# A change to a kernel

A Trainium2 kernel in raw Bass. Each change is traced through the code before it is run; then its result is given, and at the end why.

## The inputs

From the reference program:

~~~python
kernel_name = 'mk_cond_resid_d4_seqx_r8_7f607d'
~~~

The reference program's inputs, by name, type and shape:

~~~text
x: float32 [128, 32, 128]
itok_B_0_2: int32 [128]
itok_Sx32_0_1023: int32 [32, 32]
condB_uprev: float32 [128]
itok_B_0_7: int32 [128]
itok_B_0_15: int32 [128]
mask_SxS_bk0: bool [32, 32]
mask_Sx32_bk1: bool [32, 32]
L0_cond_W1: float32 [128, 32]
L0_cond_b1: float32 [32]
L0_cond_v: float32 [32]
L1_cond_Wq: float32 [128, 128]
L1_cond_bq: float32 [128]
L1_cond_Wk: float32 [128, 128]
L1_cond_bk: float32 [128]
L1_cond_Wv: float32 [128, 128]
L1_cond_bv: float32 [128]
L1_cond_Wo: float32 [128, 128]
L1_cond_bo: float32 [128]
L2_cond_wi: float32 [512, 128]
L2_cond_wo: float32 [128, 512]
L2_cond_common_wi_a: float32 [16, 128]
L2_cond_common_wi_b: float32 [512, 16]
L2_cond_common_wo_a: float32 [16, 512]
L2_cond_common_wo_b: float32 [128, 16]
L2_cond_experts_wi_a: float32 [8, 16, 128]
L2_cond_experts_wi_b: float32 [8, 512, 16]
L2_cond_experts_wo_a: float32 [8, 16, 512]
L2_cond_experts_wo_b: float32 [8, 128, 16]
L3_cond_fc1_w: float32 [512, 128]
L3_cond_fc1_b: float32 [512]
L3_cond_fc2_w: float32 [96, 512]
L3_cond_fc2_b: float32 [96]
L3_cond_experts_w: float32 [16, 32, 512]
L3_cond_experts_b: float32 [16, 32]
~~~

## The kernel

This version passes the check below. Parts that the changes do not touch are left out, as marked.

~~~python
from contextlib import ExitStack
import concourse.bass as bass
from concourse import mybir
F32 = mybir.dt.float32
F32R = mybir.dt.float32r
I32 = mybir.dt.int32
U8 = mybir.dt.uint8
ALU = mybir.AluOpType
ACT = mybir.ActivationFunctionType
AX = mybir.AxisListType
P = 128
B = 128
S = 32
D = 128
Q4 = P // S
G = 4
TOK = G * P
NBLK = B * S // TOK
ROWS = G * Q4
TILES = B // Q4
A0 = 32
TH = 3
H = 16
DH = D // H
HG = 4
H4 = H // HG
F = 512
FC = F // P
RANK = 16
E2 = 8
E3 = 16
PART = 32
SHARED = D - PART
SCALE = DH ** -0.5
NEG = -1e30
LAM_MAX, LAM_RATE, ALPHA = 10.0, 5.0, 2.0
I_TYPE, I_E2, I_E3, I_IDX, I_END = 0, 32, 160, 288, 320
C_SIGN, C_IOTA, C_U, C_HEAD, C_BQ, C_BK, C_FC1B, C_E2, C_E3, C_BO, C_BV, C_B1, C_V, C_IDENT, C_END = (
    0, 32, 64, 96, 100, 104, 108, 112, 113, 114, 115, 116, 117, 117 + P, 117 + 2 * P)
A_W1, A_Q, A_K, A_V, A_O, A_END = 0, 96, 96 + D, 96 + 2 * D, 96 + 3 * D, 96 + 4 * D
# ... lines 41 to 46 stand in the diff
            return ctx.enter_context(nc.sbuf_tensor(name, shape, dt))
        def bank(name):
            return ctx.enter_context(nc.psum_tensor(name, [P, 512], F32))
        def sem(name):
            return ctx.enter_context(nc.semaphore(name))
        ints_s = sb("ints_s", [P, I_END], I32)
        bools_s = sb("bools_s", [P, 2 * S // 4], I32)
        cols_s = sb("cols_s", [P, C_END])
# ... lines 55 to 70 stand in the diff
        idxm = sb("idxm", [P, S])
        mk = sb("mk", [P, 2 * S])
        ctab = sb("ctab", [P, S])
        ltab = sb("ltab", [P, S])
        ztab = sb("ztab", [P, S])
# ... lines 76 to 81 left out
        oh2 = sb("oh2", [P, B])
        oh3 = sb("oh3", [E3 + 1, B])
        e3i = sb("e3i", [P, B], I32)
        fbias = sb("fbias", [D, B])
        bo_eff = sb("bo_eff", [D, 1])
        spare = sb("spare", [P, 1])
        xT, xN = sb("xT", [D, TOK]), sb("xN", [P, G, D])
# ... lines 89 to 94 left out
        x1T = sb("x1T", [D, TOK])
        bqk = sb("bqk", [P, 2])
        qT = sb("qT", [P, TOK])
        kb = sb("kb", [P, H4, TOK])
        vb = sb("vb", [P, G, H, Q4, DH + 1])
        sc = sb("sc", [P, 2, H, S])
        rmax = sb("rmax", [P, 2, H])
        ex = sb("ex", [P, 2, H, S])
        pt = sb("pt", [P, 2, H, S])
        rc = sb("rc", [P, 2, G, Q4])
        on = sb("on", [P, G, Q4, HG, DH])
# ... lines 106 to 119 stand in the diff
        pA0, pA1, pS0, pS1, pV, pB0, pB1, pB2 = (
            bank(n) for n in ("pA0", "pA1", "pS0", "pS1", "pV", "pB0", "pB1", "pB2"))
        pS = [pS0, pS1]
        GIN = [pB1, pB2, pS0, pS1]
        ld_small, ld_attn, ld_ffn, ld_rw = sem("ld_small"), sem("ld_attn"), sem("ld_ffn"), sem("ld_rw")
        ld_xT, ld_xN, st_out = sem("ld_xT"), sem("ld_xN"), sem("st_out")
        prep = sem("prep")
        w_high, w_low = sem("w_high"), sem("w_low")
        bias_sb = sem("bias_sb")
        prep_act, prep_pe, prep_pool = sem("prep_act"), sem("prep_pe"), sem("prep_pool")
        tables, vblk_sb = sem("tables"), sem("vblk_sb")
        h_ps, th_sb, s_ps = sem("h_ps"), sem("th_sb"), sem("s_ps")
        l0_step, l0_exp, pool_ps, x1_sb = sem("l0_step"), sem("l0_exp"), sem("pool_ps"), sem("x1_sb")
        q_ps, k_ps, v_ps = sem("q_ps"), sem("k_ps"), sem("v_ps")
        bqk_sb, q_sb, k_sb, v_sb = sem("bqk_sb"), sem("q_sb"), sem("k_sb"), sem("v_sb")
        sc_begun, sc_ps, sc_sb, mx_sb = sem("sc_begun"), sem("sc_ps"), sem("sc_sb"), sem("mx_sb")
        sub_sb, ex_sb, pt_sb, pv_ps = sem("sub_sb"), sem("ex_sb"), sem("pt_sb"), sem("pv_ps")
# ... lines 137 to 145 stand in the diff
        def at(eng, s, value):
            if isinstance(value, int) and value <= 0:
                return
            eng.wait_ge(s, value)
        N_SMALL, N_ATTN, N_FFN, N_RW = 5, 2, 2, 1 + FC
        PREP_VEC = [0]
        def bias_steps(first, last):
            n = last - first
            def by_token(x):
                return x[:, :].unsqueeze(1).to_broadcast([P, n, S])
            def by_tile(x):
                return x[:, first:last].unsqueeze(2).to_broadcast([P, n, S])
            b, t = bias[:, first:last, :], btmp[:, first:last, :]
            return ((b, by_token(ltab), by_tile(sparse), ALU.mult),
                    (t, by_token(ntab), by_tile(dense), ALU.mult), (b, b, t, ALU.add))
        block = ctx.enter_context(nc.Block())
        @block.sync
        def _(sp):
            sp.dma_start(ints_s[:, :], ints).then_inc(ld_small, 16)
            sp.dma_start(bools_s[:, :], bools).then_inc(ld_small, 16)
            sp.dma_start(cols_s[:, :], cols).then_inc(ld_small, 16)
            for a, b in ((0, TH * A0), (TH * A0, P)):
                sp.dma_start(scorer_s[a:b, :], cols[0:b - a, C_B1:C_V + 1]).then_inc(ld_small, 16)
            def load_xT(i):
                at(sp, x1_sb, i)
                sp.dma_start(xT[:, :], xt[i]).then_inc(ld_xT, 16)
            def load_xN(i):
                at(sp, pool_ps, i)
                sp.dma_start(xN[:, :, :], xn[i]).then_inc(ld_xN, 16)
# ... lines 175 to 177 left out
            def store(i):
                at(sp, res_sb, i + 1)
                sp.dma_start(out[i], o_s[:, :, :]).then_inc(st_out, 16)
            sp.sem_inc(st_out, 16)
            load_xT(0)
            for dst, src in ((attn_s, attn_w), (rank_s, rank_w)):
                sp.dma_start(dst[:, :], src).then_inc(ld_attn, 16)
            load_xN(0)
            for a, b in ((0, W_I), (W_I, W_END)):
                sp.dma_start(ffn_s[:, a:b], ffn_w[:, a:b]).then_inc(ld_ffn, 16)
            load_x(1)
            sp.dma_start(e3t_s[:, :, :, :], e3t).then_inc(ld_rw, 16)
            for c in range(FC):
# ... lines 191 to 200 stand in the diff
        @block.gpsimd
        def _(pool):
            pool.memset(vblk[:, :], 0.0).then_inc(vblk_sb, 1)
            pool.memset(poolP[:, :, :], 0.0).then_inc(prep_pool, 1)
            pool.memset(vb[:, :, :, :, :], 0.0).then_inc(prep_pool, 1)
            pool.wait_ge(prep_pool, 2)
            for q in range(Q4):
# ... lines 208 to 210 left out
            for q in range(Q4):
                k = slice(S * q, S * q + S)
                pool.tensor_copy(vblk[k, k], scorer_s[k, 1:2].to_broadcast([S, S])).then_inc(vblk_sb, 1)
            pool.wait_ge(vblk_sb, 1 + Q4)
            def subtract_max(i, g):
                at(pool, mx_sb, G * i + g + 1)
                pool.tensor_tensor(sc[:, g % 2, :, :], sc[:, g % 2, :, :],
                                   rmax[:, g % 2, :].unsqueeze(2).to_broadcast([P, H, S]),
                                   ALU.subtract).then_inc(sub_sb, 1)
            def biased_x3(i):
                at(pool, x3_sb, 2 * i + 1)
                at(pool, x3t_ps, i)
                pool.tensor_tensor(x3b[:, :].rearrange("p (r s) -> p r s", s=S),
                                   x3T[:, :].rearrange("p (r s) -> p r s", s=S),
                                   fbias[:, bass.ds(ROWS * i, ROWS)].unsqueeze(2).to_broadcast([P, ROWS, S]),
                                   ALU.add).then_inc(x3b_sb, 1)
            def expert_weights(i, part):
                if part == 0:
                    at(pool, fin_ps, i + 1)
                for r in range(Q4 * part, Q4 * part + Q4):
                    e = pool.value_load(e3i[0:1, bass.ds(ROWS * i + r, 1)], min_val=0, max_val=E3 - 1)
# ... lines 232 to 241 stand in the diff
                k = slice(S * hg, S * hg + S)
# ... lines 243 to 255 stand in the diff
            pool.tensor_tensor(*of_dense).then_inc(bias_sb, 1)
            pool.wait_ge(bias_sb, 2)
# ... lines 258 to 263 stand in the diff
                    pool.wait_ge(ld_rw, 16 * N_RW)
                subtract_max(n, 0)
                subtract_max(n, 1)
                expert_weights(n - 1, 0)
                subtract_max(n, 2)
                expert_weights(n - 1, 1)
                subtract_max(n, 3)
                expert_weights(n - 1, 2)
                expert_weights(n - 1, 3)
                biased_x3(n - 1)
# ... lines 274 to 279 stand in the diff
        @block.scalar
        def _(act):
            act.wait_ge(ld_small, 16 * N_SMALL)
            act.activation(lam[:, :], cols_s[:, C_U:C_U + TILES], ACT.Exp, scale=-LAM_RATE).then_inc(prep_act, 1)
            def tanh(i):
# ... lines 285 to 293 left out
            def values(i):
                at(act, v_ps, i + 1)
                for q in range(Q4):
                    part = slice(S * q, S * q + S)
                    act.activation(vb[part, :, :, q, 0:DH].rearrange("p g h d -> p (g h) d"),
                                   pV[part, :].rearrange("p (n d) -> p n d", d=DH), ACT.Copy).then_inc(v_sb, 1)
            def exps(i, g):
                t = G * i + g
                at(act, sub_sb, t + 1)
                at(act, pt_sb, t - 1)
# ... lines 304 to 320 stand in the diff
            act.wait_ge(prep_pool, 2 + Q4)
# ... lines 322 to 340 stand in the diff
                if next_block:
                    tanh(n + 1)
                if last is not None:
                    token_major(last)
                if next_block:
                    l0_exps(n + 1)
                exps(n, 0)
                values(n)
                exps(n, 1)
                relu(n - 1, 0)
                relu(n - 1, 1)
                exps(n, 2)
                relu(n - 1, 2)
# ... lines 354 to 359 stand in the diff
            step_of(1, None)
            with act.Fori(2, NBLK - 1) as n:
                step_of(n, n - 2)
            step_of(NBLK - 1, NBLK - 3, False)
# ... lines 364 to 369 stand in the diff
        @block.tensor
        def _(pe):
            mm = pe.matmul
            def scorer_in(i):
                at(pe, ld_xT, 16 * (i + 1))
                at(pe, x2_sb, i - 1)
                rows = xT[:, :].rearrange("p (g q s) -> p g q s", g=G, q=Q4)
                for q in range(Q4):
                    last = mm(pV[S * q:S * q + S, 0:P], w1_s[:, 0:A0], rows[:, :, q, :], start=True, stop=True)
                last.then_inc(h_ps, 1)
            def scorer_out(i):
                at(pe, th_sb, i + 1)
                at(pe, q_sb, i)
                mm(pA1[:, 0:P], vblk[:, :], th[:, :], start=True, stop=True).then_inc(s_ps, 1)
            def pooling(i):
# ... lines 385 to 387 left out
                for g in range(G):
                    last = mm(pA0[:, P * g:P * g + P], xN[:, g, :], poolP[:, g, :], start=True, stop=True)
                last.then_inc(pool_ps, 1)
            def project(i, ps, w, done):
                at(pe, x1_sb, i + 1)
                mm(ps[:, :], w[:, :], x1T[:, :], start=True, stop=True).then_inc(done, 1)
# ... lines 394 to 397 left out
            def values(i):
                at(pe, th_sb, min(i + 2, NBLK) if isinstance(i, int) else i + 2)
                for g in range(G):
                    last = mm(pV[:, P * g:P * g + P], x1T[:, P * g:P * g + P], wv_s[:, :], start=True, stop=True)
                last.then_inc(v_ps, 1)
            def by_head(ps):
                return ps[:, :].rearrange("p (h g t) -> p h g t", h=H4, g=G)
            def scores(i, pair):
                if pair == 0:
                    at(pe, q_sb, i + 1)
                    at(pe, k_sb, i + 1)
                    at(pe, g_sb, FC * (i - 1))
                at(pe, sc_sb, HG * i + 2 * pair)
                pe.sem_inc(sc_begun, 1)
                last = [None, None]
                for g in range(G):
                    for q in range(Q4):
                        row = slice(P * g + S * q, P * g + S * q + S)
                        for u in range(2):
                            k = slice(S * (2 * pair + u), S * (2 * pair + u) + S)
                            last[u] = mm(by_head(pS[u])[S * q:S * q + S, :, g, :], qT[k, row], kb[k, :, row],
# ... lines 419 to 421 left out
            def weigh(i, hg):
                at(pe, pt_sb, HG * i + hg + 1)
                if hg == 0:
                    at(pe, v_sb, Q4 * (i + 1))
                if hg == 2:
                    at(pe, on_sb, HG * i + 2)
                w = Q4 * (DH + 1)
                for g in range(G):
                    for h4 in range(H4):
                        at_col = (hg % 2) * G * w + g * w
                        last = mm(pV[S * h4:S * h4 + S, at_col:at_col + w], pt[:, hg % 2, G * h4 + g, :],
                                  vb[:, g, H4 * hg + h4, :, :], start=True, stop=True)
                last.then_inc(pv_ps, 1)
            def attn_out(i):
                at(pe, o_sb, i + 1)
                mm(pV[:, :], wo_s[:, :], oT[:, :, :], start=True, stop=True).then_inc(wo_ps, 1)
            def parts3(ps, w, x, start, stop, low=None):
                mm(ps, w[0], x[0], start=start, stop=False)
                mm(ps, w[1], x[0], start=False, stop=False)
                if low is not None:
                    at(pe, *low)
                return mm(ps, w[0], x[1], start=False, stop=stop)
            def weight(first, c=0):
                return [w[:, first + P * c:first + P * c + P] for w in ffn_p]
            def chunk(pair, c):
                return [w[:, c, :] for w in pair]
            def whole(pair):
                return [w[:, :] for w in pair]
            HID = [pB1, pB2, pB0, pB1]
# ... lines 451 to 487 stand in the diff
                for g in range(G):
                    last = pe.transpose(pB0[:, P * g:P * g + P], x3b[:, P * g:P * g + P], ident[:, :])
                last.then_inc(x3t_ps, 1)
            def final(i, g):
                if g == 0:
                    at(pe, rw_sb, ROWS * (i + 1))
                    at(pe, g_sb, FC * (i + 1))
                for c in range(FC):
                    for q in range(Q4):
                        tok = slice(P * g + S * q, P * g + S * q + S)
                        last = mm(pB2[S * q:S * q + S, P * g:P * g + P], hT[:, c, tok],
                                  rw[:, Q4 * g + q, c, :], start=(c == 0), stop=(c == FC - 1))
                if g == G - 1:
                    last.then_inc(fin_ps, 1)
            def factor(first, width):
                return rank_s[0:RANK, first:first + width]
            def prepare_wi():
                mm(pB0[:, :], factor(R_IA, D), factor(R_IB, F), start=True, stop=True).then_inc(prep_pe, 1)
            def prepare_wo():
                for c in range(FC):
                    last = mm(pB1[:, P * c:P * c + P], factor(R_OA + P * c, P), factor(R_OB, D), start=True, stop=True)
                last.then_inc(prep_pe, 1)
                mm(pB2[:, 0:1], wo_s[:, :], cols_s[:, C_BV:C_BV + 1], start=True, stop=True).then_inc(prep_pe, 1)
            def prepare_last_bias():
                pe.wait_ge(prep, P_E3)
                mm(pB2[:, P:P + B], rank_s[:, R_FB:R_END], oh3[:, :], start=True, stop=True).then_inc(prep_pe, 1)
# ... lines 514 to 518 left out
            pe.wait_ge(vblk_sb, 1 + Q4)
            scorer_out(0)
            prepare_wo()
            pe.wait_ge(prep_pool, 2 + Q4)
            pooling(0)
            prepare_last_bias()
            queries(0)
# ... lines 526 to 543 stand in the diff
                if last is not None:
                    token_major(last)
                if next_block:
                    scorer_in(n + 1)
                if last is not None:
# ... lines 549 to 566 left out
                hidden_expert(n - 1, 1)
                weigh(n, 0)
                hidden(n - 1, 2)
                hidden_expert(n - 1, 2)
                weigh(n, 1)
# ... lines 572 to 583 stand in the diff
            step_of(1, None)
            with pe.Fori(2, NBLK - 1) as n:
                step_of(n, n - 2)
            step_of(NBLK - 1, NBLK - 3, False)
            low(NBLK - 1)
            token_major(NBLK - 2)
            for g in range(G):
                final(NBLK - 2, g)
# ... lines 592 to 600 stand in the diff
            for g in range(G):
                final(NBLK - 1, g)
        @block.vector
        def _(dve):
            tt, ts, stt = dve.tensor_tensor, dve.tensor_scalar, dve.scalar_tensor_tensor
            def step(ins):
                PREP_VEC[0] += 1
                ins.then_inc(prep, 1)
                dve.wait_ge(prep, PREP_VEC[0])
            def wrap(col, width, n):
                x, t = intf[:, col:col + width], btmp[:, 0:4, :].rearrange("p a b -> p (a b)")[:, 0:width]
                step(ts(t, x, 0.0, float(n), ALU.is_lt, ALU.mult))
                step(tt(x, x, t, ALU.add))
                step(ts(x, x, 0.0, float(n - 1), ALU.max, ALU.min))
            def prepare_pooling():
                dve.wait_ge(ld_small, 16 * N_SMALL)
                step(dve.tensor_copy(intf[:, :], ints_s[:, :]))
                step(ts(cnt[:, :], intf[:, I_TYPE:I_TYPE + TILES], 0.0, None, ALU.is_equal))
                step(stt(neg_c[:, :], intf[:, I_TYPE:I_TYPE + TILES], 1.0, cnt[:, :], ALU.is_equal, ALU.subtract))
                mask_tokens(0, G)
                count_tokens(0, G)
            def mask_tokens(first, last):
                n = last - first
                step(tt(masked[:, first:last, :], cols_s[:, C_SIGN:C_SIGN + S].unsqueeze(1).to_broadcast([P, n, S]),
                        neg_c[:, first:last].unsqueeze(2).to_broadcast([P, n, S]), ALU.is_equal))
            def count_tokens(first, last):
                c = cnt[:, first:last]
                step(dve.tensor_reduce(c, masked[:, first:last, :], AX.X, ALU.add))
                step(ts(c, c, -1.0, float(S), ALU.mult, ALU.add))
            def prepare_ids():
                step(dve.tensor_copy(e3i[:, :], intf[:, I_E3:I_E3 + B]))
# ... lines 632 to 637 stand in the diff
                step(stt(idxm[:, :], intf[:, I_IDX:I_IDX + S], 1.0, mk[:, S:2 * S], ALU.add, ALU.mult))
                step(ts(idxm[:, :], idxm[:, :], -1.0, None, ALU.add))
                step(tt(hits[:, :, :], idxm[:, :].unsqueeze(1).to_broadcast([P, S, S]),
                        cols_s[:, C_IOTA:C_IOTA + S].unsqueeze(2).to_broadcast([P, S, S]), ALU.is_equal))
            def prepare_counts():
                step(dve.tensor_reduce(ntab[:, :], hits[:, :, :], AX.X, ALU.add))
                step(ts(ctab[:, :], ntab[:, :], 1.0, None, ALU.max))
                assert PREP_VEC[0] == P_COUNT
            def prepare_strength():
                step(ts(ztab[:, :], ntab[:, :], -0.5, -2 * NEG, ALU.add, ALU.mult))
                step(ts(ntab[:, :], mk[:, 0:S], -1.0, None, ALU.add))
                dve.wait_ge(prep_act, 1)
                step(ts(lam[:, :], lam[:, :], LAM_MAX, 2.0, ALU.mult, ALU.min))
                step(ts(sparse[:, :], lam[:, :], 1.0, None, ALU.is_ge))
                step(stt(dense[:, :], lam[:, :], 1.0, lam[:, :], ALU.is_lt, ALU.mult))
            def prepare_bias():
                dve.wait_ge(prep_act, 2)
                step(tt(ltab[:, :], ltab[:, :], ztab[:, :], ALU.min))
                for args in bias_steps(0, G):
                    step(tt(*args))
                assert PREP_VEC[0] == P_BIAS
            def prepare_products():
                dve.wait_ge(prep_pe, 4)
                dve.wait_ge(ld_ffn, 16 * N_FFN)
                for first, ps in ((W_I, pB0), (W_O, pB1)):
                    w = ffn_s[:, first:first + F]
                    step(stt(w, ps[:, :], ALPHA, w, ALU.mult, ALU.add))
                assert PREP_VEC[0] == P_PRODUCTS
                step(tt(bo_eff[:, :], pB2[:, 0:1], cols_s[:, C_BO:C_BO + 1], ALU.add))
                step(dve.tensor_copy(fbias[:, :], pB2[:, P:P + B]))
            def pool_weights(i, part):
                n = L0_STEPS * i
                if part == 0:
                    at(dve, s_ps, i + 1)
                    stt(l0s[:, :, :], masked[:, bass.ds(G * i, G), :], NEG,
                        pA1[:, 0:P].rearrange("p (g l) -> p g l", g=G), ALU.mult, ALU.add).then_inc(l0_step, 1)
# ... lines 674 to 676 left out
                    tt(l0s[:, :, :], l0s[:, :, :], l0m[:, :].unsqueeze(2).to_broadcast([P, G, S]),
                       ALU.subtract).then_inc(l0_step, 1)
                    return
                at(dve, l0_exp, i + 1)
                dve.tensor_reduce(l0d[:, :], l0e[:, :, :], AX.X, ALU.add).then_inc(l0_step, 1)
                at(dve, l0_step, n + 4)
                tt(l0r[:, :], l0d[:, :], cnt[:, bass.ds(G * i, G)], ALU.mult).then_inc(l0_step, 1)
# ... lines 684 to 686 left out
                tt(l0e[:, :, :], l0e[:, :, :], l0c[:, :].unsqueeze(2).to_broadcast([P, G, S]),
                   ALU.mult).then_inc(l0_step, 1)
                at(dve, l0_step, n + 7)
                for q in range(Q4):
                    k = slice(S * q, S * q + S)
                    dve.transpose(poolP[k, :, k], l0e[k, :, :]).then_inc(l0_step, 1)
            def x1(i):
                at(dve, pool_ps, i + 1)
                at(dve, x2_sb, i)
                tt(x1T[:, :], pA0[:, :], xT[:, :], ALU.add).then_inc(x1_sb, 1)
            def keys(i):
                at(dve, k_ps, i + 1)
                stt(kb[:, :, :], pA0[:, :].unsqueeze(1).to_broadcast([P, H4, TOK]), bqk[:, 1:2],
                    cols_s[:, C_HEAD:C_HEAD + H4].unsqueeze(2).to_broadcast([P, H4, TOK]),
                    ALU.add, ALU.mult).then_inc(k_sb, 1)
            def score_max(i, g):
# ... lines 703 to 705 left out
                stt(sc[:, g % 2, :, :].rearrange("p (h g) t -> p h (g t)", h=H4),
                    pS[g % 2][:, :].rearrange("p (h t) -> p h t", h=H4), SCALE,
                    bias[:, bass.ds(G * i, G), :].rearrange("p (o g) t -> p o (g t)", o=1).to_broadcast([P, H4, P]),
                    ALU.mult, ALU.add).then_inc(sc_sb, 1)
# ... lines 710 to 716 left out
            def normalise(i, pair):
                n = G // 2 * i + pair
# ... lines 719 to 722 left out
                for u in range(2):
                    tt(on[:, :, :, 2 * pair + u, :],
                       sums[:, H * u:H * u + H, 0:DH].rearrange("p (g q) d -> p g q d", q=Q4),
                       rc[:, u, :, :].unsqueeze(3).to_broadcast([P, G, Q4, DH]), ALU.mult).then_inc(on_sb, 1)
                if pair == 0:
# ... lines 728 to 730 left out
            def x2(i):
                at(dve, wo_ps, i + 1)
                stt(x2T[:, :], pV[:, :], bo_eff[:, 0:1], x1T[:, :], ALU.add, ALU.add).then_inc(x2_sb, 1)
            def x2_low(i):
                at(dve, x2h_sb, i + 1)
                tt(x2p[1][:, :], x2T[:, :], x2p[0][:, :], ALU.subtract).then_inc(x2l_sb, 1)
            def rows_of(x, i):
# ... lines 738 to 760 stand in the diff
                at(dve, x3_sb, 2 * i + 2)
                tt(x3p[1][:, :], x3T[:, :], x3p[0][:, :], ALU.subtract).then_inc(x3l_sb, 1)
            def result(i):
                at(dve, fin_ps, i + 2)
                at(dve, x3n_sb, i + 1)
                at(dve, st_out, 16 * (i + 1))
                tt(o_s[:, :, :].rearrange("p g d -> p (g d)"), pB2[:, :], x3n[:, :], ALU.add).then_inc(res_sb, 1)
            prepare_pooling()
            prepare_hits()
            wrap(I_E2, B, E2)
# ... lines 771 to 773 left out
            wrap(I_E3, B, E3)
# ... lines 775 to 798 left out
            def step_of(n, last, next_block=True):
                if last is not None:
                    x2_low(n - 1)
                mask_low(n - 1)
# ... lines 803 to 808 left out
                score_max(n, 1)
                if last is not None:
                    result(last)
                if next_block:
# ... lines 813 to 828 stand in the diff
                if next_block:
                    x1(n + 1)
            step_of(1, None)
            with dve.Fori(2, NBLK - 1) as n:
                step_of(n, n - 2)
            step_of(NBLK - 1, NBLK - 3, False)
# ... lines 835 to 849 stand in the diff
    import concourse.bacc as bacc
    from concourse.bass_utils import run_bass_kernel_spmd
    a = {k: np.asarray(v) for k, v in inputs.items()}
    def ca(x):
        return np.ascontiguousarray(x)
    def quads(x):
        return np.tile(x, (Q4, 1))
    def by_tile(x):
        return np.repeat(x.reshape(TILES, Q4).T, S, axis=0)
    x = a["x"]
    ints = np.zeros((P, I_END), np.int32)
    ints[:, I_TYPE:I_E2] = by_tile(a["itok_B_0_2"])
    ints[:, I_E2:I_E3] = a["itok_B_0_7"][None, :]
    ints[:, I_E3:I_IDX] = a["itok_B_0_15"][None, :]
    ints[E3, I_E3:I_IDX] = E3 - 1
    ints[:, I_IDX:I_END] = quads(a["itok_Sx32_0_1023"])
# ... lines 866 to 871 left out
    cols[:, C_HEAD:C_HEAD + H4] = ((p % S) // DH)[:, None] == np.arange(H4)[None, :]
    cols[:, C_BQ:C_BQ + HG] = quads(a["L1_cond_bq"].reshape(HG, S).T)
    cols[:, C_BK:C_BK + HG] = quads(a["L1_cond_bk"].reshape(HG, S).T)
    cols[:, C_FC1B:C_FC1B + FC] = a["L3_cond_fc1_b"].reshape(FC, P).T
    cols[:, C_E2] = p // (P // E2)
    cols[:, C_E3] = np.minimum(p, E3 - 1)
    cols[:, C_BO] = a["L1_cond_bo"]
    by_head = lambda w: w.reshape(HG, H4, DH, -1).transpose(1, 0, 2, 3).reshape(D, -1)
# ... lines 880 to 885 left out
    rank_w = np.zeros((E3 + 1, R_END), np.float32)
    rank_w[0:RANK, 0:R_FB] = np.concatenate([a["L2_cond_common_wi_a"], a["L2_cond_common_wi_b"].T,
                                             a["L2_cond_common_wo_a"], a["L2_cond_common_wo_b"].T], axis=1)
    rank_w[0:E3, R_FB + SHARED:R_END] = a["L3_cond_experts_b"]
    rank_w[E3, R_FB:R_FB + SHARED] = a["L3_cond_fc2_b"]
    chunks = lambda w: w.T.reshape(FC, P, -1).transpose(1, 0, 2)
    flat = lambda w: chunks(w).reshape(P, -1)
    ffn_w = np.concatenate([
        a["L2_cond_experts_wi_a"].reshape(P, D).T,
        a["L2_cond_experts_wi_b"].transpose(0, 2, 1).reshape(P, F),
        a["L2_cond_experts_wo_b"].transpose(0, 2, 1).reshape(P, D),
        a["L3_cond_fc1_w"].T,
        flat(a["L2_cond_experts_wo_a"].reshape(P, F)),
        a["L2_cond_wi"].T,
        flat(a["L2_cond_wo"])], axis=1)
    arrays = {
        "xt": x.reshape(NBLK, TOK, D).transpose(0, 2, 1),
        "xn": x.reshape(NBLK, G, P, D).transpose(0, 2, 1, 3),
        "ints": ints, "bools": bools, "cols": cols, "attn_w": attn_w, "rank_w": rank_w, "ffn_w": ffn_w,
        "fc2t": chunks(a["L3_cond_fc2_w"]),
        "e3t": a["L3_cond_experts_w"].reshape(E3, PART, FC, P).transpose(3, 0, 2, 1),
# ... lines 907 to 913 left out
    out = nc.dram_tensor("out_dram", (NBLK, P, G, D), F32, kind="ExternalOutput").ap()
# ... lines 915 to 917 left out
    return np.ascontiguousarray(got.transpose(0, 2, 1, 3)).reshape(B, S, D)
~~~

## The check

Each version is built for the chip and then run in the instruction-level simulator with its race detector on. The run must end, and the outputs must be finite and agree with the reference within bounds. A version can fail by a data race, a semaphore race, a deadlock, NaN or inf, wrong values, a read of memory that it has not written, or a refusal by the build. The simulator fills memory that was never written with NaN and refuses most reads of bytes that still belong to an earlier tile.

## Change 1, to the kernel above

~~~diff
--- before.py
+++ after.py
@@ -41,6 +41,9 @@
 R_IA, R_IB, R_OA, R_OB, R_FB, R_END = 0, D, D + F, D + 2 * F, 2 * D + 2 * F, 3 * D + 2 * F
 W_EIA, W_EIB, W_EOB, W_FC1, W_EOA, W_I, W_O, W_END = (
     0, P, P + F, 2 * P + F, 2 * P + 2 * F, 2 * P + 3 * F, 2 * P + 4 * F, 2 * P + 5 * F)
+N_EIA, N_EIB, N_FC1, N_I, N_END = 0, P, P + F, P + 2 * F, P + 3 * F
+EARLY = W_END + R_END + I_END
+DMA_ROWS = [r for r in range(ROWS) if r % Q4 != Q4 - 1]
 def cond_resid_kernel(nc, xt, xn, ints, bools, cols, attn_w, rank_w, ffn_w, fc2t, e3t, out):
     with ExitStack() as ctx:
         def sb(name, shape, dt=F32):
@@ -55,16 +58,23 @@
         attn_s = sb("attn_s", [D, A_END])
         w1_s, wq_s, wk_s, wv_s, wo_s = (attn_s[:, a:b] for a, b in (
             (A_W1, A_Q), (A_Q, A_K), (A_K, A_V), (A_V, A_O), (A_O, A_END)))
-        rank_s = sb("rank_s", [E3 + 1, R_END])
-        ffn_s = sb("ffn_s", [P, W_END])
+        rwo = sb("rwo", [P, ROWS, FC, D])
+        early = rwo[:, :, :, :].rearrange("p r c d -> p (r c d)")
+        ffn_s = early[:, 0:W_END]
+        rank_s = early[0:E3 + 1, W_END:W_END + R_END]
+        intf = early[:, W_END + R_END:W_END + R_END + I_END]
+        aT, bpair = (early[:, a:b] for a, b in ((EARLY, EARLY + F), (EARLY + F, EARLY + F + 2 * D)))
+        bpair = bpair.rearrange("p (k d) -> p k d", k=2)
         ident = cols_s[:, C_IDENT:C_IDENT + P]
         scorer_s = sb("scorer_s", [P, 2])
         vblk = sb("vblk", [P, P])
         e3t_s = sb("e3t_s", [P, E3, FC, PART])
         def parts(name, shape):
             return sb(name + "_h", shape, F32R), sb(name + "_l", shape, F32R)
-        ffn_p = parts("ffn", [P, W_END])
-        intf = sb("intf", [P, I_END])
+        ffn_p = parts("ffn", [P, N_END])
+        emask = sb("emask", [P, 2])
+        weff = sb("weff", [P, E2, FC, D])
+        e2i = sb("e2i", [P, B], I32)
         neg_c = sb("neg_c", [P, TILES])
         masked = sb("masked", [P, TILES, S])
         cnt = sb("cnt", [P, TILES])
@@ -106,14 +116,15 @@
         oT = sb("oT", [P, G, P])
         x2T = sb("x2T", [D, TOK])
         x2p = parts("x2", [D, TOK])
-        lowm, lowm2 = sb("lowm", [P, TOK]), sb("lowm2", [P, TOK])
-        lowp, lowp2 = parts("lowp", [P, TOK]), parts("lowp2", [P, TOK])
-        hid = parts("hid", [P, FC, TOK])
+        lowm = sb("lowm", [P, TOK])
+        lowp = parts("lowp", [P, TOK])
+        outn = lowm[:, :].rearrange("p (g d) -> p g d", g=G)
         x3T = sb("x3T", [D, TOK])
         x3p = parts("x3", [D, TOK])
         x3b = sb("x3b", [D, TOK])
         x3n = sb("x3n", [P, TOK])
         hT = sb("hT", [P, FC, TOK])
+        hid = hT
         btmp = hT[:, 0:2, :].rearrange("p c (r s) -> p (c r) s", s=S)
         rw = sb("rw", [P, ROWS, FC, D])
         o_s = sb("o_s", [P, G, D])
@@ -137,9 +148,11 @@
         rc_sb, on_sb, o_sb = sem("rc_sb"), sem("on_sb"), sem("o_sb")
         wo_ps, x2_sb, x2h_sb, x2l_sb = sem("wo_ps"), sem("x2_sb"), sem("x2h_sb"), sem("x2l_sb")
         low_ps, low_sb, lowl_sb = sem("low_ps"), sem("low_sb"), sem("lowl_sb")
-        low2_ps, low2_sb, lowl2_sb = sem("low2_ps"), sem("low2_sb"), sem("lowl2_sb")
-        hid_ps, hid_sb, hidl_sb = sem("hid_ps"), sem("hid_sb"), sem("hidl_sb")
-        out_ps, x3_sb, x3b_sb = sem("out_ps"), sem("x3_sb"), sem("x3b_sb")
+        hid_ps, hid_sb, rwo_sb, rwp_sb = sem("hid_ps"), sem("hid_sb"), sem("rwo_sb"), sem("rwp_sb")
+        aT_ps, aT_sb, bpair_sb, weff_ps, weff_sb = (
+            sem("aT_ps"), sem("aT_sb"), sem("bpair_sb"), sem("weff_ps"), sem("weff_sb"))
+        out_ps, outn_sb, outT_ps = sem("out_ps"), sem("outn_sb"), sem("outT_ps")
+        x3_sb, x3b_sb = sem("x3_sb"), sem("x3b_sb")
         x3l_sb, x3t_ps, x3n_sb = sem("x3l_sb"), sem("x3t_ps"), sem("x3n_sb")
         g_ps, g_sb = sem("g_ps"), sem("g_sb")
         rw_sb, fin_ps, res_sb = sem("rw_sb"), sem("fin_ps"), sem("res_sb")
@@ -191,10 +204,24 @@
                 sp.dma_start(rw[:, :, c, 0:SHARED],
                              fc2t[:, c, :].unsqueeze(1).to_broadcast([P, ROWS, SHARED])).then_inc(ld_rw, 16)
             load_x(2)
+            def gather(i):
+                for r in DMA_ROWS:
+                    if r % Q4 == 0:
+                        at(sp, out_ps, G * (i - 1) + r // Q4 + 1)
+                    e = sp.value_load(e2i[0:1, bass.ds(ROWS * i + r, 1)], min_val=0, max_val=E2 - 1)
+                    sp.dma_start(rwo[:, r, :, :].rearrange("p c d -> p (c d)"),
+                                 weff[:, bass.ds(e, 1), :, :].rearrange("p o c d -> p (o c d)")).then_inc(rwo_sb, 16)
+            sp.wait_ge(prep, P_IDS)
+            sp.wait_ge(weff_sb, E2)
+            sp.wait_ge(w_low, 3)
+            gather(0)
             with sp.Fori(3, NBLK) as n:
                 load_x(n)
+                gather(n - 2)
                 store(n - 3)
+            gather(NBLK - 2)
             store(NBLK - 3)
+            gather(NBLK - 1)
             store(NBLK - 2)
             store(NBLK - 1)
             sp.wait_ge(st_out, 16 * (NBLK + 1))
@@ -232,10 +259,17 @@
                     pool.tensor_copy(rw[:, r, :, SHARED:D],
                                      e3t_s[:, bass.ds(e, 1), :, :].rearrange("p o c n -> p (o c) n"))\
                         .then_inc(rw_sb, 1)
-            def weight_lows(first, last, n):
+            def out_weights(i):
+                for g in range(G):
+                    at(pool, out_ps, G * (i - 1) + g + 1)
+                    row = Q4 * g + Q4 - 1
+                    e = pool.value_load(e2i[0:1, bass.ds(ROWS * i + row, 1)], min_val=0, max_val=E2 - 1)
+                    pool.tensor_copy(rwo[:, row, :, :].rearrange("p c d -> p (c d)"),
+                                     weff[:, bass.ds(e, 1), :, :].rearrange("p o c d -> p (o c d)")).then_inc(rwp_sb, 1)
+            def weight_lows(to, first, width, n):
                 at(pool, w_high, n)
-                pool.tensor_tensor(ffn_p[1][:, first:last], ffn_s[:, first:last], ffn_p[0][:, first:last],
-                                   ALU.subtract).then_inc(w_low, 1)
+                pool.tensor_tensor(ffn_p[1][:, to:to + width], ffn_s[:, first:first + width],
+                                   ffn_p[0][:, to:to + width], ALU.subtract).then_inc(w_low, 1)
             pool.wait_ge(prep_pool, 2 + Q4)
             pool.wait_ge(ld_small, 16 * N_SMALL)
             for hg in range(HG):
@@ -243,13 +277,22 @@
                 pool.tensor_copy(bqk[k, :], cols_s[k, C_BQ:C_BK + HG].rearrange("p (b a) -> p a b", b=2)[:, hg, :])\
                     .then_inc(bqk_sb, 1)
             pool.wait_ge(bqk_sb, HG)
-            weight_lows(0, W_I, 1)
-            pool.wait_ge(w_low, 1)
+            weight_lows(N_EIA, W_EIA, P + F, 1)
+            weight_lows(N_FC1, W_FC1, F, 2)
+            pool.wait_ge(w_low, 2)
+            halves = cols_s[:, C_HEAD:C_HEAD + H4].rearrange("p (k o) -> p k o", k=2)
+            pool.tensor_tensor(emask[:, :], halves[:, :, 0], halves[:, :, 1], ALU.add).then_inc(bpair_sb, 1)
+            pool.wait_ge(bpair_sb, 1)
+            pool.tensor_tensor(emask[:, :], emask[:, :], emask[:, :], ALU.add).then_inc(bpair_sb, 1)
+            pool.wait_ge(bpair_sb, 2)
+            pool.tensor_tensor(bpair[:, :, :], ffn_s[:, W_EOB:W_FC1].unsqueeze(1).to_broadcast([P, 2, D]),
+                               emask[:, :].unsqueeze(2).to_broadcast([P, 2, D]), ALU.mult).then_inc(bpair_sb, 1)
+            pool.wait_ge(bpair_sb, 3)
             subtract_max(0, 0)
             subtract_max(0, 1)
             subtract_max(0, 2)
             subtract_max(0, 3)
-            weight_lows(W_I, W_END, 2)
+            weight_lows(N_I, W_I, F, 3)
             of_sparse, of_dense, both = bias_steps(G, TILES)
             pool.wait_ge(prep, P_BIAS)
             pool.tensor_tensor(*of_sparse).then_inc(bias_sb, 1)
@@ -258,6 +301,9 @@
             pool.tensor_tensor(*both).then_inc(bias_sb, 1)
             def step_of(n):
                 at(pool, x3b_sb, n - 1)
+                if isinstance(n, int) and n == 1:
+                    pool.wait_ge(weff_sb, E2)
+                out_weights(n - 1)
                 if isinstance(n, int) and n == 1:
                     pool.wait_ge(bias_sb, 3)
                 if isinstance(n, int) and n == 1:
@@ -274,6 +320,7 @@
             step_of(1)
             with pool.Fori(2, NBLK) as n:
                 step_of(n)
+            out_weights(NBLK - 1)
             for part in range(G):
                 expert_weights(NBLK - 1, part)
             biased_x3(NBLK - 1)
@@ -304,17 +351,31 @@
                 act.activation(ex[:, g % 2, :, :], sc[:, g % 2, :, :], ACT.Exp).then_inc(ex_sb, 1)
             def relu(i, c):
                 at(act, hid_ps, FC * i + c + 1)
-                act.activation(hid[0][:, c, :], [pB1, pB2, pB0, pB1][c][:, :], ACT.Relu).then_inc(hid_sb, 1)
+                act.activation(hid[:, c, :], [pB1, pB2, pB0, pB1][c][:, :], ACT.Relu).then_inc(hid_sb, 1)
             def gelu(i, c):
                 at(act, g_ps, FC * i + c + 1)
                 act.activation(hT[:, c, :], GIN[c][:, :], ACT.Gelu,
                                bias=cols_s[:, C_FC1B + c:C_FC1B + c + 1]).then_inc(g_sb, 1)
+            def out_rows(i):
+                at(act, out_ps, G * (i + 1))
+                act.activation(outn[:, :, :].rearrange("p g d -> p (g d)"), pB2[:, :], ACT.Copy).then_inc(outn_sb, 1)
+            def out_factor():
+                act.wait_ge(aT_ps, 1)
+                act.activation(aT[:, :], pB0[:, :], ACT.Copy).then_inc(aT_sb, 1)
+            def expert_out(u):
+                e, c = 2 * (u // 2), 2 * (u % 2)
+                act.wait_ge(weff_ps, u + 1)
+                act.activation(weff[:, e:e + 2, c:c + 2, :].rearrange("p k c d -> p c k d"),
+                               [pB1, pB2, pB0][u % 3][:, :].rearrange("p (c k d) -> p c k d", c=2, k=2),
+                               ACT.Copy).then_inc(weff_sb, 1)
             def x2_high(i):
                 at(act, x2_sb, i + 1)
                 act.activation(x2p[0][:, :], x2T[:, :], ACT.Copy).then_inc(x2h_sb, 1)
             def table(n, function):
                 at(act, tables, 2 * n - (2 if function is ACT.Exp else 1))
                 act.activation(spare[:, :], cols_s[:, C_IOTA:C_IOTA + 1], function).then_inc(tables, 1)
+            def weight_highs(to, first, width):
+                act.activation(ffn_p[0][:, to:to + width], ffn_s[:, first:first + width], ACT.Copy).then_inc(w_high, 1)
             def token_major(i):
                 at(act, x3t_ps, i + 1)
                 act.activation(x3n[:, :], pB0[:, :], ACT.Copy).then_inc(x3n_sb, 1)
@@ -322,19 +383,31 @@
             tanh(0)
             l0_exps(0)
             act.wait_ge(ld_ffn, 16 * N_FFN)
-            act.activation(ffn_p[0][:, 0:W_I], ffn_s[:, 0:W_I], ACT.Copy).then_inc(w_high, 1)
+            weight_highs(N_EIA, W_EIA, P + F)
+            weight_highs(N_FC1, W_FC1, F)
             act.wait_ge(prep, P_COUNT)
             act.activation(ltab[:, :], ctab[:, :], ACT.Ln).then_inc(prep_act, 1)
             act.wait_ge(bqk_sb, HG)
             queries(0)
             act.wait_ge(prep, P_PRODUCTS)
-            act.activation(ffn_p[0][:, W_I:W_END], ffn_s[:, W_I:W_END], ACT.Copy).then_inc(w_high, 1)
+            weight_highs(N_I, W_I, F)
             tanh(1)
             values(0)
-            for g in range(G):
-                exps(0, g)
+            out_factor()
+            exps(0, 0)
+            expert_out(0)
+            exps(0, 1)
+            expert_out(1)
+            exps(0, 2)
+            expert_out(2)
+            expert_out(3)
+            exps(0, 3)
+            expert_out(4)
+            expert_out(5)
             l0_exps(1)
+            expert_out(6)
             x2_high(0)
+            expert_out(7)
             def step_of(n, last, next_block=True):
                 queries(n)
                 table(n, ACT.Exp)
@@ -354,6 +427,7 @@
                 relu(n - 1, 3)
                 exps(n, 3)
                 table(n, ACT.Gelu)
+                out_rows(n - 1)
                 x2_high(n)
                 for c in range(FC):
                     gelu(n - 1, c)
@@ -364,6 +438,7 @@
             token_major(NBLK - 2)
             for c in range(FC):
                 relu(NBLK - 1, c)
+            out_rows(NBLK - 1)
             for c in range(FC):
                 gelu(NBLK - 1, c)
             token_major(NBLK - 1)
@@ -451,37 +526,63 @@
             def low(i):
                 at(pe, x2h_sb, i + 1)
                 at(pe, x3_sb, 2 * i - 1)
-                parts3(pB0[:, :], weight(W_EIA), whole(x2p), True, True, (x2l_sb, i + 1)).then_inc(low_ps, 1)
+                parts3(pB0[:, :], weight(N_EIA), whole(x2p), True, True, (x2l_sb, i + 1)).then_inc(low_ps, 1)
             def hidden(i, c):
                 if c == 1:
                     at(pe, res_sb, i)
                 if c == 2:
                     at(pe, x3n_sb, i)
                 if c == 3:
-                    at(pe, hidl_sb, FC * i + 1)
-                parts3(HID[c][:, :], weight(W_I, c), whole(x2p), True, False)
+                    at(pe, hid_sb, FC * i + 1)
+                parts3(HID[c][:, :], weight(N_I, c), whole(x2p), True, False)
             def hidden_expert(i, c):
                 at(pe, low_sb, 2 * (i + 1))
-                parts3(HID[c][:, :], weight(W_EIB, c), whole(lowp), False, True, (lowl_sb, i + 1)).then_inc(hid_ps, 1)
-            def low2(i):
-                at(pe, hidl_sb, FC * i + 2)
+                parts3(HID[c][:, :], weight(N_EIB, c), whole(lowp), False, True, (lowl_sb, i + 1)).then_inc(hid_ps, 1)
+            def out_rows(i):
+                at(pe, hid_sb, FC * (i + 1))
+                for g in range(G):
+                    at(pe, rwo_sb, 16 * len(DMA_ROWS) // G * (G * i + g + 1))
+                    at(pe, rwp_sb, G * i + g + 1)
+                    for c in range(FC):
+                        for q in range(Q4):
+                            tok = slice(P * g + S * q, P * g + S * q + S)
+                            last = mm(pB2[S * q:S * q + S, P * g:P * g + P], hid[:, c, tok],
+                                      rwo[:, Q4 * g + q, c, :], start=(c == 0), stop=(c == FC - 1))
+                    last.then_inc(out_ps, 1)
+            def out_turn(i):
+                at(pe, outn_sb, i + 1)
+                for g in range(G):
+                    last = pe.transpose(pB0[:, P * g:P * g + P], outn[:, g, :], ident[:, :])
+                last.then_inc(outT_ps, 1)
+            def out_factor():
+                pe.wait_ge(ld_ffn, 16 * N_FFN)
+                pe.wait_ge(prep, P_PRODUCTS + 2)
                 for c in range(FC):
-                    at(pe, hid_sb, FC * i + c + 1)
-                    last = parts3(pB2[:, :], weight(W_EOA, c), chunk(hid, c), c == 0, c == FC - 1,
-                                  (hidl_sb, FC * i + c + 1))
-                last.then_inc(low2_ps, 1)
-            def out2(i):
-                for c in range(FC):
-                    parts3(pB0[:, :], weight(W_O, c), chunk(hid, c), c == 0, False)
-            def out2_expert(i):
-                at(pe, low2_sb, 2 * (i + 1))
-                parts3(pB0[:, :], weight(W_EOB), whole(lowp2), False, True, (lowl2_sb, i + 1)).then_inc(out_ps, 1)
+                    last = pe.transpose(pB0[:, P * c:P * c + P], ffn_s[:, W_EOA + P * c:W_EOA + P * c + P],
+                                        ident[:, :])
+                last.then_inc(aT_ps, 1)
+            def expert_out(u):
+                j, ps = u // 2, [pB1, pB2, pB0][u % 3]
+                if u == 0:
+                    pe.wait_ge(bpair_sb, 3)
+                    pe.wait_ge(aT_sb, 1)
+                at(pe, weff_sb, u - 2)
+                first = 2 * (u % 2)
+                base = ffn_s[:, W_O + P * first:W_O + P * first + 2 * P]
+                mm(ps[:, :], ident[:, :],
+                   base.rearrange("p (c d) -> p c d", c=2).unsqueeze(2).to_broadcast([P, 2, 2, D]),
+                   start=True, stop=False)
+                for c in range(2):
+                    k = slice(S * j, S * j + S)
+                    last = mm(ps[:, 2 * P * c:2 * P * c + 2 * P], aT[k, P * (first + c):P * (first + c) + P],
+                              bpair[k, :, :], start=False, stop=(c == 1))
+                last.then_inc(weff_ps, 1)
             def fc1(i, c):
                 if c == 0:
                     at(pe, x3_sb, 2 * (i + 1))
                 if c == 2:
                     at(pe, sc_sb, G * NBLK if isinstance(i, int) and i == NBLK - 1 else G * (i + 2))
-                parts3(GIN[c][:, :], weight(W_FC1, c), whole(x3p), True, True, (x3l_sb, i + 1)).then_inc(g_ps, 1)
+                parts3(GIN[c][:, :], weight(N_FC1, c), whole(x3p), True, True, (x3l_sb, i + 1)).then_inc(g_ps, 1)
             def token_major(i):
                 at(pe, x3b_sb, i + 1)
                 at(pe, low_sb, 2 * NBLK if isinstance(i, int) and i == NBLK - 1 else 2 * (i + 2) - 1)
@@ -526,18 +627,27 @@
             keys(0)
             scorer_in(1)
             values(0)
+            out_factor()
             scores(0, 0)
+            expert_out(0)
             scorer_out(1)
             scores(0, 1)
+            expert_out(1)
             weigh(0, 0)
+            expert_out(2)
+            expert_out(3)
             weigh(0, 1)
+            expert_out(4)
             weigh(0, 2)
+            expert_out(5)
             weigh(0, 3)
+            expert_out(6)
             attn_out(0)
+            expert_out(7)
             pooling(1)
             def step_of(n, last, next_block=True):
                 if last is None:
-                    pe.wait_ge(w_low, 2)
+                    pe.wait_ge(w_low, 3)
                 low(n - 1)
                 queries(n)
                 keys(n)
@@ -572,12 +682,11 @@
                 hidden(n - 1, 3)
                 hidden_expert(n - 1, 3)
                 weigh(n, 2)
-                low2(n - 1)
+                out_rows(n - 1)
                 weigh(n, 3)
-                out2(n - 1)
-                out2_expert(n - 1)
                 if next_block:
                     pooling(n + 1)
+                out_turn(n - 1)
                 attn_out(n)
                 for c in range(FC):
                     fc1(n - 1, c)
@@ -592,9 +701,8 @@
             for c in range(FC):
                 hidden(NBLK - 1, c)
                 hidden_expert(NBLK - 1, c)
-            low2(NBLK - 1)
-            out2(NBLK - 1)
-            out2_expert(NBLK - 1)
+            out_rows(NBLK - 1)
+            out_turn(NBLK - 1)
             for c in range(FC):
                 fc1(NBLK - 1, c)
             token_major(NBLK - 1)
@@ -632,6 +740,8 @@
                 step(ts(oh3[:, :], intf[0:E3 + 1, I_E3:I_E3 + B], cols_s[0:E3 + 1, C_E3:C_E3 + 1], None, ALU.is_equal))
                 assert PREP_VEC[0] == P_E3
                 step(ts(oh2[:, :], intf[:, I_E2:I_E2 + B], cols_s[:, C_E2:C_E2 + 1], ALPHA, ALU.is_equal, ALU.mult))
+                step(dve.tensor_copy(e2i[:, :], intf[:, I_E2:I_E2 + B]))
+                assert PREP_VEC[0] == P_IDS
             def prepare_hits():
                 step(dve.tensor_copy(mk[:, :], bools_s[:, :].bitcast(U8)))
                 wrap(I_IDX, S, S)
@@ -738,23 +848,15 @@
                 return x[:, bass.ds(ROWS * i, ROWS)].unsqueeze(2).to_broadcast([P, ROWS, S])
             def by_row(x):
                 return x[:, :].rearrange("p (r s) -> p r s", s=S)
-            def mask_low(i, ps=None, whole=None, pair=None, seen=None, done=None, low_done=None):
-                ps, whole, pair, seen, done, low_done = (
-                    ps or pB0, whole or lowm, pair or lowp, seen or low_ps, done or low_sb, low_done or lowl_sb)
-                at(dve, seen, i + 1)
-                tt(by_row(whole), by_row(ps), rows_of(oh2, i), ALU.mult).then_inc(done, 1)
-                at(dve, done, 2 * i + 1)
-                dve.tensor_copy(pair[0][:, :], whole[:, :]).then_inc(done, 1)
-                at(dve, done, 2 * i + 2)
-                tt(pair[1][:, :], whole[:, :], pair[0][:, :], ALU.subtract).then_inc(low_done, 1)
-            def mask_low2(i):
-                mask_low(i, pB2, lowm2, lowp2, low2_ps, low2_sb, lowl2_sb)
-            def relu_low(i, c):
-                at(dve, hid_sb, FC * i + c + 1)
-                stt(hid[1][:, c, :], [pB1, pB2, pB0, pB1][c][:, :], 0.0, hid[0][:, c, :],
-                    ALU.max, ALU.subtract).then_inc(hidl_sb, 1)
+            def mask_low(i):
+                at(dve, low_ps, i + 1)
+                tt(by_row(lowm), by_row(pB0), rows_of(oh2, i), ALU.mult).then_inc(low_sb, 1)
+                at(dve, low_sb, 2 * i + 1)
+                dve.tensor_copy(lowp[0][:, :], lowm[:, :]).then_inc(low_sb, 1)
+                at(dve, low_sb, 2 * i + 2)
+                tt(lowp[1][:, :], lowm[:, :], lowp[0][:, :], ALU.subtract).then_inc(lowl_sb, 1)
             def x3(i):
-                at(dve, out_ps, i + 1)
+                at(dve, outT_ps, i + 1)
                 tt(x3T[:, :], pB0[:, :], x2T[:, :], ALU.add).then_inc(x3_sb, 1)
                 at(dve, x3_sb, 2 * i + 1)
                 dve.tensor_copy(x3p[0][:, :], x3T[:, :]).then_inc(x3_sb, 1)
@@ -813,16 +915,11 @@
                     pool_weights(n + 1, 1)
                 turn(n, 0)
                 score_max(n, 2)
-                relu_low(n - 1, 0)
                 turn(n, 1)
                 score_max(n, 3)
                 turn(n, 2)
                 normalise(n, 0)
-                relu_low(n - 1, 1)
-                relu_low(n - 1, 2)
-                relu_low(n - 1, 3)
                 turn(n, 3)
-                mask_low2(n - 1)
                 normalise(n, 1)
                 x3(n - 1)
                 x2(n)
@@ -835,15 +932,13 @@
             x2_low(NBLK - 1)
             mask_low(NBLK - 1)
             result(NBLK - 2)
-            for c in range(FC):
-                relu_low(NBLK - 1, c)
-            mask_low2(NBLK - 1)
             x3(NBLK - 1)
             result(NBLK - 1)
 P_COUNT = 18
 P_E3 = 23
-P_PRODUCTS = 31
-P_BIAS = 37
+P_IDS = 25
+P_PRODUCTS = 32
+P_BIAS = 38
 L0_STEPS = 11
 def kernel(**inputs):
     import numpy as np
~~~

### Trace

1. Hunks in order.
 - Constants N_*, EARLY and DMA_ROWS (12 of 16 rows).
 - `rwo` is new. `ffn_s`, `rank_s`, `intf`, `aT` and `bpair` become views of it.
 - `ffn_p` shrinks. `emask`, `weff` and `e2i` are new.
 - `lowm2`, `lowp2` and the old `hid` go. `outn` aliases `lowm`, and `hid` aliases `hT`.
 - Semaphores: low2_*, lowl2_*, hidl go; rwo_sb, rwp_sb, aT_*, bpair_sb, weff_*, outn_sb and outT_ps come.
 - SP gains `gather`, which increments rwo_sb.
 - Pool gains `out_weights`, `emask` and `bpair`; the lows become three pieces.
 - ACT gains `out_rows`, `out_factor` and `expert_out`, and the highs become three pieces.
 - PE: low2/out2 are replaced by `out_rows` (pB2) and `out_turn` (pB0). `out_factor` (pB0) and `expert_out` (pB1, pB2, pB0) are added.
 - DVE: `e2i` is added, `relu_low` and `mask_low2` are removed, and `x3` waits on outT_ps.
 - P_IDS is 25, P_PRODUCTS 32, P_BIAS 38.

2. Space. Added: rwo 32768 bytes, weff 16384, e2i 512, emask 8, in all 49672 per partition. Removed: ffn_s 11264, rank_s 5632, intf 1280, ffn_p 2 x 4608 = 9216, lowm2 and lowp2 6144, hid pair 16384, in all 49920. The total falls slightly. EARLY is 2816 + 1408 + 320 = 4544, and bpair ends at 5312, inside the 8192 elements of rwo.

3. Prep counts. oh3 stands at 23, oh2 at 24 and e2i at 25, which is P_IDS. Strength adds 5 and the two products bring 32. `bo_eff` and `fbias` bring 34, which is P_PRODUCTS + 2. Bias adds 4, giving 38. The constants agree.

4. Can `out_factor` on PE deadlock at `prep >= 34`? It stands before `scores(0, 0)`. DVE cannot need those scores before 34, because `score_max` uses bias and the count assertions put the bias at 38, after the products. `prep_pe` reaches 4 through work earlier on PE, and ld_ffn is issued by SP without any of this. The cycle does not exist.

5. May gather(0) overwrite the early views? `sp.wait_ge(weff_sb, E2)` implies all eight `expert_out` units, hence the reads of W_O, aT and bpair, and prep 34, hence the readers of rank_s. `w_low >= 3` covers ffn_s on ACT and Pool. `prep >= P_IDS` covers the last intf read, the e2i copy. Pool's row 3 is elements 1536 to 2047, overlapping W_I at 1792, read by Pool's own third low. That read and the later write are on the same engine, and Pool waits for `bias_sb` values from instructions after it. These bytes are safe on the printed lines.

6. Values of weff. emask[p,k] is 1 where (p%32)//16 == k, then doubled to 2 = ALPHA. Expert p//16 is 2j + k for partitions 32j onward. aT holds rank by hidden channel, so `aT.T @ bpair` gives 2·A_e·B_e for both experts of the pair, added to the base by the identity matmul. Each full-bank `start=True` precedes the two `start=False` adds on disjoint columns. The ACT copy maps (c k d) to experts e and e+1. Units rotate over three banks, and `at(pe, weff_sb, u - 2)` guards each reuse: unit 3 needs 1, the copy of unit 0. The arithmetic is right.

7. Aliases. `outn` on `lowm`: the DVE reads end at lowl_sb, which `hidden_expert` waits for before hid_ps, hid_sb and out_ps. The next write of lowm needs low_ps n+1, whose matmul follows out_turn. `hid` on `hT` also meets btmp: relu(0,0) comes after exps(1,1), which needs subtract_max(1,1), and Pool reaches that only after `bias_sb >= 3`. Whether final(n-2) precedes relu(n-1,0) in the steady loop depends on left-out PE lines; nothing is concluded there. In the tail, final(6) stands before hidden(7).

8. Removed waits: hidl_sb, low2_* and lowl2_* had their own consumers, all removed except `hidden` at c == 3. `hidden` c == 3 now waits for hid_sb 4i+1, the relu that reads pB1, which is what the bank reuse needs.

9. SP order. gather(n-2) follows load_x(n), which needs x1_sb n, produced at the end of step n-2. PE wants gather(n-2) in step n-1. The store ahead of it, n-4, needs a result from step n-2. The tail puts gather(6), store(5), gather(7): out_ps for block 6 comes in step 7, as does result(5). SP does not close a cycle.

10. Now rwo_sb. The increments are one per DMA: `.then_inc(rwo_sb, 16)` for rows 0,1,2, then 4,5,6, then 8,9,10, then 12,13,14. The wait is `at(pe, rwo_sb, 16 * len(DMA_ROWS) // G * (G * i + g + 1))`, which is 48·(4i+g+1). For i = 0 the four waits are 48, 96, 144 and 192.

11. What separates the groups for i = 0? `at(sp, out_ps, G * (i - 1) + r // Q4 + 1)` has values -3, -2, -1, 0, so `at` returns at once. All twelve DMAs can be in flight on one semaphore, 192 in total. The first wait asks for 48, any 48 of them. Does queue order rescue it? The Trainium skill's DMA page says a DMA's 16 counts are posted by separate engines that finish independently, that completion is not FIFO per issuing engine, and that two DMAs in flight sharing a semaphore let the later one's early increments fill the earlier one's count. So 48 can be met with row 2 partly absent and rows 4 to 6 partly counted. PE then reads `rwo[:, 0..3]` while row 2 is being written.

12. Middle trip, i = 3. The group g DMAs wait for out_ps 8+g+1, which says block 2 finished with those rows. Once block 2's out_rows is complete, the `out_ps` waits of all four groups are met, and PE's wait for 48·13 = 624 comes only after further work. Nothing makes group 1 wait for group 0's arrival. Last trip, i = 7: the same, with 48·29 = 1392. Only g = 3, where the sum is the total issued so far, is exact, because the next gather needs out_ps from this block.

13. Does another printed wait hold group 0 complete before group 1 issues? SP waits on nothing of rwo_sb. The other load semaphores are waited at totals (`16 * N_SMALL`, `16 * N_FFN`, `16 * N_RW`), or have one load in flight at a time. The partial wait is new here.

14. Pool's side, rwp_sb: single increments from one queue with waits 4i+g+1, and Pool instructions are FIFO, so each value has one meaning.

15. Weighing. Layout, counts, algebra and early aliasing hold, and no cycle shows. The first fault to be met is the wait on rwo_sb at 48 in out_rows(0): increments of different, mutually unordered DMAs can satisfy it. It exists on every schedule as an ambiguous wait. The matching data race on rwo rows is its consequence and would come second. The expectation is a report of a semaphore race; a pass is possible only if the detector treats DMAs of one queue as finishing in order.

Verdict before the run: it fails with a semaphore race (chance of passing: 22 in 100).

### Result

The version failed with a semaphore race.

~~~text
SemaphoreRace: PE (I-2844) waits for semaphore $150 rwo_sb >= 48, which can be met by SP (I-95) (incremented it to 16), SP (I-111) (incremented it to 32), SP (I-127) (incremented it to 48) and also by SP (I-239) (incremented it to 160), SP (I-255) (incremented it to 176), SP (I-271) (incremented it to 192): on hardware the wait may pass after either.
~~~

## Trying a fix

Step 11 found it: PE's `rwo_sb >= 48` can be met by DMAs reaching 16, 32, 48 or by those reaching 160, 176, 192. A repair must count every DMA issued; one wait for the block's total, ahead of the `g` loop, does so without new semaphores.

~~~diff
--- before.py
+++ after.py
@@ -541,6 +541,6 @@
             def out_rows(i):
                 at(pe, hid_sb, FC * (i + 1))
+                at(pe, rwo_sb, 16 * len(DMA_ROWS) * (i + 1))
                 for g in range(G):
-                    at(pe, rwo_sb, 16 * len(DMA_ROWS) // G * (G * i + g + 1))
                     at(pe, rwp_sb, G * i + g + 1)
                     for c in range(FC):
~~~

Each wait becomes 192·(i+1), the sum of all twelve DMAs through block i. The next block's first DMA needs `out_ps` 4i+1, which PE posts only after this wait, so no foreign count can fill it. Block i's last group needs only block i-1's `out_ps`, so no cycle arises. Space is unchanged. What remains is a hidden fault, chiefly `hid` on `hT` against `final` in left-out lines, or the early views under `rwo`. Chance of passing: 77 in 100.

The patched version passed the check.

The run confirms that the whole-block wait clears the reported race; no chip ran it. It cures the fault but adds more order than needed: group 0 now waits for all twelve DMAs, giving up `out_rows`' per-group start. "A repair must count every DMA issued" is too strict: one semaphore for each of the four groups, with 48 added per block, would keep that start, since group g of the next block needs `out_ps` 4i+g+1, which PE posts only after its wait for group g. "Block i's last group needs only block i-1's `out_ps`" leaves out SP's earlier `load_x` and `store` waits. The feared "hidden fault", partly a guess at left-out lines, did not show.

## Why change 1 failed

By the Trainium skill's DMA page, completion is not FIFO per issuing engine, so a partial sum on a shared semaphore does not say which rows have landed while other DMAs that add to it are in flight. Before the change `low2` and `out2` took their weights from `ffn_p`, filled once by ACT and Pool, with no per-block DMA. By the page a chip could be harmed too: PE could multiply by `rwo` rows not yet written. That is not run.

The trace in hindsight. The forecast before the first run was right, and steps 10 and 11 decided it.

Step 12 is false in "Only g = 3, where the sum is the total issued so far, is exact, because the next gather needs out_ps from this block". Group 0 of `gather(i+1)` needs only 4i+1, which PE reaches before its group 3 wait. In the tail `gather(6)` follows `store(4)` with no load between, so after `out_ps` 21 it can feed the wait for 1152. The patched version waits before it posts 4i+1, which closes this as well.

Step 13's claim on the other load semaphores rests partly on left-out lines, such as those waiting on `ld_attn` and `ld_xN`. Step 7 left the order of `final` and `relu` in the loop open; the patched version passed with those lines unchanged. The data race on `rwo` that step 15 ranked second goes with the repair.

To carry over. When a change puts several DMAs on one semaphore and waits for part of the sum, check that every DMA on it that the value does not count is ordered after the wait, or after the increments that the value counts; otherwise wait for the full sum or give the groups separate semaphores.
